# A change to a kernel

A Trainium2 kernel in Tile. Each change is traced through the code before it is run; then its result is given, and at the end why.

## The inputs

From the reference program:

~~~python
kernel_name = 'mk_gps_d1_gnn_r16_cd2c35'
~~~

The reference program's inputs, by name, type and shape:

~~~text
x: float32 [625, 1024]
src: int32 [20000]
dst: int32 [20000]
L0_gnn_W_self0: float32 [1024, 1024]
L0_gnn_W_neigh0: float32 [1024, 1024]
L0_gnn_b0: float32 [1024]
L0_gnn_W_self1: float32 [1024, 1024]
L0_gnn_W_neigh1: float32 [1024, 1024]
L0_gnn_b1: float32 [1024]
L0_mix_Wq: float32 [1024, 1024]
L0_mix_Wk: float32 [1024, 1024]
L0_mix_Wv: float32 [1024, 1024]
L0_mix_Wo: float32 [1024, 1024]
L0_mix_bo: float32 [1024]
L0_ffn_router_w: float32 [1024, 8]
L0_ffn_w1: float32 [8, 1024, 1024]
L0_ffn_w2: float32 [8, 1024, 1024]
L0_ffn_shared_gate_up: float32 [1024, 2048]
L0_ffn_shared_down: float32 [1024, 1024]
L0_ffn_shared_gate_w: float32 [1024, 1]
~~~

## The kernel

This version passes the check below. Lines that stand in the diff are not repeated here, as marked.

~~~python
from contextlib import ExitStack
import concourse.bass as bass
import concourse.tile as tile
from concourse import mybir
from concourse.bass import ds
from concourse._compat import with_exitstack
from concourse.masks import make_identity
F32 = mybir.dt.float32
F32R = mybir.dt.float32r
F16 = mybir.dt.float16
BF16 = mybir.dt.bfloat16
I32 = mybir.dt.int32
U32 = mybir.dt.uint32
AF = mybir.ActivationFunctionType
ALU = mybir.AluOpType
AX = mybir.AxisListType
N = 625
T = 125
NT = N // T
NP = N + 1
D = 1024
KT = D // 128
E = 20000
EC = E // T
GC = 32
HW = 313
NE = 8
CAP = 256
OVB = 6
ROWS = NE * CAP + OVB * 128
PARTS = ((0, 314), (314, 312))
EPS = 1e-5
MAGIC = 1.5 * 2.0 ** 23
@with_exitstack
def gps_layer(ctx: ExitStack, tc: tile.TileContext, x, src, dst,
              ws0, wn0, b0, ws1, wn1, b1, wq, wk, wv, wo, bo,
              router_w, w1, w2, sgu, sdown, sgw, out):
    nc = tc.nc
    const = ctx.enter_context(tc.tile_pool(name="const", bufs=1))
    big = ctx.enter_context(tc.tile_pool(name="big", bufs=6))
    wts = ctx.enter_context(tc.tile_pool(name="wts", bufs=3))
    tmp = ctx.enter_context(tc.tile_pool(name="tmp", bufs=3))
    small = ctx.enter_context(tc.tile_pool(name="small", bufs=4))
    psum = ctx.enter_context(tc.tile_pool(name="psum", bufs=8, space=bass.MemoryType.PSUM))
    dram = ctx.enter_context(tc.tile_pool(name="dram", bufs=1, space=bass.MemoryType.DRAM))
    def slot_t(name, dt=F32R):
        t = big.tile([128, KT, NP], dt, name=name, tag="big")
        return t
    def slot_n(name, dt=F32):
        t = big.tile([128, NT, D], dt, name=name, tag="big")
        return t
    def bank(name="ps"):
        return psum.tile([128, 512], F32, name=name, tag="ps")
    def split(srcap, hi, lo):
# ... lines 55 to 61 stand in the diff
        def add(self, ap):
            self.todo.append(ap)
# ... lines 64 to 78 stand in the diff
            lo = wts.tile([128, D], F32R, name="wlo", tag="wlo")
            split(r, hi, lo)
            b = ap.shape[2]
            return (hi.rearrange("p (a b) -> p a b", b=b), lo.rearrange("p (a b) -> p a b", b=b))
    st = Stream(3)
    def cols_ap(w, o):
# ... lines 85 to 90 stand in the diff
    def add_ts(w):
        for half in range(2):
# ... lines 93 to 100 stand in the diff
    add_ts(wn1)
    add_ts(ws1)
    for o in range(KT):
# ... lines 104 to 114 stand in the diff
                c = slice(t * T, (t + 1) * T)
                for k in range(2):
                    kt = 2 * u + k
                    f = first and kt == 0
                    s = last and kt == KT - 1
# ... lines 120 to 127 stand in the diff
                s = last and kt == KT - 1
# ... lines 129 to 134 stand in the diff
    nc.gpsimd.iota(iota, pattern=[[1, N]], base=0, channel_multiplier=0,
                   allow_small_or_imprecise_dtypes=True)
    ones = const.tile([128, 128], F32, name="ones")
    nc.vector.memset(ones, 1.0)
    eps = const.tile([128, 1], F32, name="eps")
    nc.vector.memset(eps, EPS)
    mid = const.tile([128, 1], F32, name="mid")
    nc.vector.memset(mid, -2000.0 / 4096.0)
    edges = const.tile([128, 2, EC], I32, name="edges")
    nc.sync.dma_start(edges[:T, 0, :], src.rearrange("(p c) -> p c", c=EC))
# ... lines 145 to 156 stand in the diff
            nc.vector.bn_stats(stt[:T, h, :], xt[:, h * 512:(h + 1) * 512])
        mv = small.tile([128, 2], F32, name="mv")
        nc.vector.bn_aggr(mv[:T], stt[:T])
        a = small.tile([128, 1], F32, name="lna")
        nc.vector.tensor_scalar(a[:T], mv[:T, 1:2], EPS, None, op0=ALU.add)
        y = small.tile([128, 1], F32, name="lny")
        nc.scalar.activation(y[:T], a[:T], AF.Sqrt)
        nc.vector.reciprocal(y[:T], y[:T])
        z = small.tile([128, 1], F32, name="lnz")
        nc.vector.scalar_tensor_tensor(z[:T], y[:T], y[:T, 0:1], a[:T], op0=ALU.mult, op1=ALU.mult)
        nc.vector.tensor_scalar(z[:T], z[:T], -0.5, 1.5, op0=ALU.mult, op1=ALU.add)
        nc.vector.tensor_mul(y[:T], y[:T], z[:T])
        nc.vector.tensor_scalar(yt, xt, mv[:T, 0:1], y[:T, 0:1], op0=ALU.subtract, op1=ALU.mult)
    def to_t(nat, t, hi, lo):
        for g in range(2):
            ps = bank("pst").rearrange("p (a b) -> p a b", b=128)
            for k in range(4):
                kt = 4 * g + k
                nc.tensor.transpose(ps[:, k, :T], nat[:, kt * 128:(kt + 1) * 128], ident[:T, :T])
            split(ps[:, :, :T], hi[:, 4 * g:4 * g + 4, t * T:(t + 1) * T],
                  lo[:, 4 * g:4 * g + 4, t * T:(t + 1) * T])
    def pad(*tiles):
        for t in tiles:
            nc.vector.memset(t[:, :, N:NP].bitcast(F32), 0.0)
    def recip(dsttile, a, scratch):
        nc.vector.reciprocal(dsttile, a)
        nc.vector.scalar_tensor_tensor(scratch, dsttile, -1.0, a, op0=ALU.mult, op1=ALU.mult)
        nc.vector.tensor_scalar(scratch, scratch, 2.0, None, op0=ALU.add)
        nc.vector.tensor_mul(dsttile, dsttile, scratch)
    xnh, xnl = slot_t("xnh"), slot_t("xnl")
    pad(xnh, xnl)
    for t in range(NT):
        xt = tmp.tile([128, D], F32, name="xt", tag="tmp")
        nc.sync.dma_start(xt[:T], x[t * T:(t + 1) * T, :])
        layernorm(xt[:T], xt[:T])
        to_t(xt[:T], t, xnh, xnl)
    at_ctx = ExitStack()
    atp = at_ctx.enter_context(tc.tile_pool(name="atp", bufs=1))
    ath = atp.tile([128, NT, NP], F32R, name="ath")
    atl = atp.tile([128, NT, NP], F32R, name="atl")
# ... lines 197 to 265 stand in the diff
    nc.gpsimd.memset(cbd, 0.0)
    for o in range(KT):
        ps = bank("psc")
        for t in range(NT):
            c = slice(o * 128, (o + 1) * 128)
            nc.tensor.matmul(ps[:, :128], knat[:T, t, c], vnat[:T, t, c], start=t == 0, stop=t == NT - 1)
# ... lines 272 to 296 stand in the diff
            n = min(n, N - c0)
            ps = bank("psa")
            nc.tensor.matmul(ps[:, :n], cbd[:, o, :], qt[:, o, c0:c0 + n], start=True, stop=True)
            split(ps[:, :n], aoh[:, o, c0:c0 + n], aol[:, o, c0:c0 + n])
    bsum = const.tile([128, D], F32, name="bsum", tag="shared")
    btmp = tmp.tile([128, D], F32, name="btmp", tag="tmp")
    nc.gpsimd.dma_start(bsum[:T], b1[None, :].to_broadcast([T, D]))
    nc.gpsimd.dma_start(btmp[:T], bo[None, :].to_broadcast([T, D]))
    nc.gpsimd.tensor_add(bsum[:T], bsum[:T], btmp[:T])
    accd = dram.tile([N, D], F32, name="accd")
    for half in range(2):
        hs = slice(half * 512, (half + 1) * 512)
        accs = [bank("pso") for _ in range(NT)]
        ts_half(aoh, aol, accs)
        for t in range(NT):
            xr = tmp.tile([128, 512], F32, name="xr", tag="tmp")
            nc.gpsimd.dma_start(xr[:T], x[t * T:(t + 1) * T, hs])
            nc.gpsimd.tensor_add(xr[:T], xr[:T], bsum[:T, hs])
            nc.vector.tensor_add(xr[:T], accs[t][:T, :], xr[:T])
            nc.gpsimd.dma_start(accd[t * T:(t + 1) * T, hs], xr[:T])
    xsd = dram.tile([ROWS, D], F32, name="xsd")
    ysd = dram.tile([ROWS, D], F32, name="ysd")
    zt = const.tile([128, 256], F32, name="zt")
    nc.gpsimd.memset(zt, 0.0)
    zrows = [(xsd, r) for r in range(0, ROWS, 256)] + [(ysd, r) for r in range(NE * CAP, ROWS, 256)]
    for buf, r in zrows:
        nc.gpsimd.dma_start(buf[r:r + 256, :].rearrange("(p a) (c d) -> p (a c) d", p=128, d=256),
                            zt[:, None, :].to_broadcast([128, 8, 256]))
    b0n = const.tile([KT, 128], F32, name="b0n")
    nc.gpsimd.dma_start(b0n, b0.rearrange("(k p) -> k p", p=128))
    b0t = const.tile([128, KT], F32, name="b0t")
    psb = bank("psb")
    nc.tensor.transpose(psb[:, :KT], b0n, ident[:KT, :KT])
    nc.vector.tensor_copy(b0t, psb[:, :KT])
    def neighbours(xh, xl, gh, gl):
        for half in range(2):
            hs = slice(half * 512, (half + 1) * 512)
            accs = [bank("psg") for _ in range(NT)]
            ts_half(xh, xl, accs)
            for t in range(NT):
                split(accs[t][:T, :], gh[:T, t, hs], gl[:T, t, hs])
    g0h, g0l = slot_n("g0h", F32R), slot_n("g0l", F32R)
    neighbours(xnh, xnl, g0h, g0l)
    hth, htl = slot_t("hth"), slot_t("htl")
    pad(hth, htl)
    for o in range(KT):
        accs = [bank("psh") for _ in PARTS]
        ws_tile(xnh, xnl, accs, PARTS, last=False)
        fo = slice(o * 128, (o + 1) * 128)
        for (c0, n), ps in zip(PARTS, accs):
            c = slice(c0, c0 + n)
            for s in range(NT):
                nc.tensor.matmul(ps[:, :n], g0h[:T, s, fo], ath[:T, s, c], start=False, stop=False)
                nc.tensor.matmul(ps[:, :n], g0h[:T, s, fo], atl[:T, s, c], start=False, stop=False)
                nc.tensor.matmul(ps[:, :n], g0l[:T, s, fo], ath[:T, s, c], start=False, stop=s == NT - 1)
            n = min(n, N - c0)
            c = slice(c0, c0 + n)
            hr = tmp.tile([128, 314], F32, name="hr", tag="tmp")
            nc.scalar.activation(hr[:, :n], ps[:, :n], AF.Relu, bias=b0t[:, o:o + 1])
            split(hr[:, :n], hth[:, o, c], htl[:, o, c])
    g1h, g1l = slot_n("g1h", F32R), slot_n("g1l", F32R)
    neighbours(hth, htl, g1h, g1l)
    x2 = slot_n("x2")
    for half in range(2):
        hs = slice(half * 512, (half + 1) * 512)
        accs = [bank("psx") for _ in range(NT)]
        ts_half(hth, htl, accs, last=False)
        for t in range(NT):
            c = slice(t * T, (t + 1) * T)
            ps = accs[t][:T, :]
            for s in range(NT):
                nc.tensor.matmul(ps, ath[:T, s, c], g1h[:T, s, hs], start=False, stop=False)
                nc.tensor.matmul(ps, atl[:T, s, c], g1h[:T, s, hs], start=False, stop=False)
                nc.tensor.matmul(ps, ath[:T, s, c], g1l[:T, s, hs], start=False, stop=s == NT - 1)
            nc.gpsimd.dma_start(x2[:T, t, hs], accd[c, hs])
            nc.vector.tensor_add(x2[:T, t, hs], ps, x2[:T, t, hs])
    at_ctx.close()
    xfh, xfl = slot_t("xfh"), slot_t("xfl")
    pad(xfh, xfl)
    late = ctx.enter_context(tc.tile_pool(name="late", bufs=1))
    rwf = late.tile([128, KT, 10], F32, name="rwf")
    nc.gpsimd.memset(rwf, 0.0)
    nc.gpsimd.dma_start(rwf[:, :, 0:NE], router_w.rearrange("(k p) e -> p k e", p=128))
    nc.gpsimd.dma_start(rwf[:, :, NE:NE + 1], sgw.rearrange("(k p) e -> p k e", p=128))
# ... lines 381 to 398 stand in the diff
    e256 = late.tile([128, NE], F32, name="e256")
    nc.vector.tensor_scalar(e256, it8, float(CAP), None, op0=ALU.mult)
    onesb = late.tile([128, 128], BF16, name="onesb")
    nc.vector.memset(onesb, 1.0)
    before = late.tile([128, 128], BF16, name="before")
    jp = late.tile([128, 128], F32, name="jp")
    nc.gpsimd.iota(jp, pattern=[[1, 128]], base=0, channel_multiplier=-1,
                   allow_small_or_imprecise_dtypes=True)
    nc.vector.tensor_scalar(before, jp, 0.0, None, op0=ALU.is_gt)
    def rt(name, *shape, dt=F32):
        return late.tile([128, *shape], dt, name=name)
    bc = lambda ap, n: ap[:, :, None].to_broadcast([T, NT, n])
    b8 = lambda ap: ap[:, None, :].to_broadcast([T, NT, NE])
    lg = rt("lg", NT, 10)
    nc.vector.tensor_copy(lg[:T], psr[:T])
    pm, pq, pscr = rt("pm", NT), rt("pq", NT), rt("pscr", NT)
    prob = rt("prob", NT, NE)
    nc.vector.reduce_max(pm[:T], lg[:T, :, :NE], axis=AX.X)
    nc.vector.tensor_tensor(prob[:T], lg[:T, :, :NE], bc(pm[:T], NE), op=ALU.subtract)
    nc.scalar.activation(prob[:T], prob[:T], AF.Exp)
    nc.vector.reduce_sum(pm[:T], prob[:T], axis=AX.X)
    recip(pq[:T], pm[:T], pscr[:T])
    nc.vector.tensor_tensor(prob[:T], prob[:T], bc(pq[:T], NE), op=ALU.mult)
    sg = rt("sg", NT)
    nc.scalar.activation(sg[:T], lg[:T, :, NE], AF.Sigmoid)
    top = rt("top", NT, 8)
    topi = rt("topi", NT, 8, dt=U32)
    for t in range(NT):
        nc.vector.max(top[:T, t, :], prob[:T, t, :])
        nc.vector.max_index(topi[:T, t, :], top[:T, t, :], prob[:T, t, :])
    tif = rt("tif", NT, 2)
    nc.vector.tensor_copy(tif[:T], topi[:T, :, 0:2])
    oh = [rt(f"oh{k}", NT, NE) for k in range(2)]
    for k in range(2):
        nc.vector.tensor_tensor(oh[k][:T], b8(it8[:T]), bc(tif[:T, :, k], NE), op=ALU.is_equal)
    hot = rt("hot", NT, NE, dt=BF16)
    nc.vector.tensor_add(hot[:T], oh[0][:T], oh[1][:T])
    psn = bank("psn").rearrange("p (t e) -> p t e", e=NE)
    for t in range(NT + 1):
        for s in range(min(t, NT)):
            nc.tensor.matmul(psn[:, t, :] if t == NT else psn[:T, t, :],
                             onesb[:T, :] if t == NT else onesb[:T, :T], hot[:T, s, :],
                             start=s == 0, stop=t == NT and s == NT - 1)
        if t < NT:
            nc.tensor.matmul(psn[:T, t, :], before[:T, :T], hot[:T, t, :], start=t == 0, stop=True)
    rk = rt("rk", NT + 1, NE)
    nc.vector.tensor_copy(rk[:T], psn[:T, :NT + 1, :])
    cnt = rk[:T, NT, :]
    ovn, ovt = rt("ovn", NE), rt("ovt", NE)
    nc.vector.tensor_scalar(ovn[:T], cnt, float(CAP), None, op0=ALU.is_gt)
    for m in range(1, 3):
        nc.vector.scalar_tensor_tensor(ovn[:T], cnt, float(CAP + 128 * m), ovn[:T], op0=ALU.is_gt, op1=ALU.add)
    ovb = rt("ovb", NE + 1)
    nc.vector.memset(ovb, 0.0)
    for e in range(NE):
        nc.vector.tensor_add(ovb[:T, e + 1:e + 2], ovb[:T, e:e + 1], ovn[:T, e:e + 1])
    nc.vector.tensor_scalar(ovt[:T], ovb[:T, :NE], 128.0, float(NE * CAP - CAP), op0=ALU.mult, op1=ALU.add)
    nc.vector.tensor_sub(ovt[:T], ovt[:T], e256[:T])
    sm, sl = rt("sm", NT, NE), rt("sl", NT, NE)
    nc.vector.tensor_scalar(sm[:T], rk[:T, :NT, :], float(CAP), None, op0=ALU.is_ge)
    nc.vector.tensor_tensor(sm[:T], sm[:T], b8(ovt[:T]), op=ALU.mult)
    nc.vector.tensor_add(sm[:T], sm[:T], rk[:T, :NT, :])
    nc.vector.tensor_tensor(sm[:T], sm[:T], b8(e256[:T]), op=ALU.add)
    slot = [rt(f"slot{k}", NT, dt=I32) for k in range(2)]
    slf = rt("slf", NT)
    for k in range(2):
        nc.vector.tensor_mul(sl[:T], sm[:T], oh[k][:T])
        nc.vector.reduce_sum(slf[:T], sl[:T], axis=AX.X)
        nc.vector.tensor_copy(slot[k][:T], slf[:T])
    oe, oi = rt("oe", OVB), rt("oi", OVB + 1, dt=I32)
    for j in range(OVB):
        nc.vector.tensor_scalar(ovn[:1], ovb[:1, 1:], float(j), None, op0=ALU.is_le)
        nc.vector.reduce_sum(oe[:1, j:j + 1], ovn[:1], axis=AX.X)
    nc.vector.tensor_scalar(oi[:1, :OVB], oe[:1], float(NE - 1), None, op0=ALU.min)
    nc.vector.tensor_copy(oi[:1, OVB:], ovb[:1, NE:])
    for t in range(NT):
# ... lines 475 to 518 stand in the diff
            for u in range(4):
                wh, wl = nxt()
                for b in range(blocks):
                    c = slice(b * 128, (b + 1) * 128)
                    for k in range(2):
                        kt = 2 * u + k
                        nc.tensor.matmul(accs[b], he[:, 0, kt, c], wh[:, k, :], start=kt == 0, stop=False)
                        nc.tensor.matmul(accs[b], he[:, 0, kt, c], wl[:, k, :], start=False, stop=False)
                        nc.tensor.matmul(accs[b], he[:, 1, kt, c], wh[:, k, :], start=False, stop=kt == KT - 1)
            for b in range(blocks):
# ... lines 529 to 554 stand in the diff
            nc.gpsimd.indirect_dma_start(
                out=ys[k][:T, t, :], out_offset=None, in_=ysd[:, :],
                in_offset=bass.IndirectOffsetOnAxis(ap=slot[k][:T, t:t + 1], axis=0))
    for half in range(2):
        hs = slice(half * 512, (half + 1) * 512)
        accs = [bank("psz") for _ in range(NT)]
        ts_half(sth, stl, accs)
        for t in range(NT):
            o = x2[:T, t, hs]
            for k in range(2):
                nc.vector.scalar_tensor_tensor(o, ys[k][:T, t, hs], top[:T, t, k:k + 1], o, op0=ALU.mult, op1=ALU.add)
            nc.vector.scalar_tensor_tensor(o, accs[t][:T, :], sg[:T, t:t + 1], o, op0=ALU.mult, op1=ALU.add)
            nc.sync.dma_start(out[t * T:(t + 1) * T, hs], o)
_INS = ['x', 'src', 'dst', 'L0_gnn_W_self0', 'L0_gnn_W_neigh0', 'L0_gnn_b0', 'L0_gnn_W_self1',
        'L0_gnn_W_neigh1', 'L0_gnn_b1', 'L0_mix_Wq', 'L0_mix_Wk', 'L0_mix_Wv', 'L0_mix_Wo', 'L0_mix_bo',
        'L0_ffn_router_w', 'L0_ffn_w1', 'L0_ffn_w2', 'L0_ffn_shared_gate_up', 'L0_ffn_shared_down',
        'L0_ffn_shared_gate_w']
_OUTS = [((N, D), 'float32')]
def kernel(**inputs):
    import numpy as _np
    import concourse.bacc as _bacc
    import concourse.tile as _tile
    from concourse import mybir as _mybir
    from concourse.bass_utils import run_bass_kernel_spmd as _run
    nc = _bacc.Bacc("TRN2", target_bir_lowering=False, num_devices=1)
    arrays, args = {}, []
    for name in _INS:
        a = _np.ascontiguousarray(inputs[name])
        arrays[f"in_{name}_dram"] = a
        args.append(nc.dram_tensor(f"in_{name}_dram", a.shape, _mybir.dt.from_np(a.dtype), kind="ExternalInput").ap())
    for i, (shape, dtype) in enumerate(_OUTS):
        dt = _mybir.dt.from_np(_np.dtype(dtype))
        args.append(nc.dram_tensor(f"out_{i}_dram", shape, dt, kind="ExternalOutput").ap())
    with _tile.TileContext(nc) as tc:
        gps_layer(tc, *args)
    r = _run(nc, [arrays], core_ids=[0])
    got = tuple(r.results[0][f"out_{i}_dram"] for i in range(len(_OUTS)))
    return got[0]
~~~

## The check

Each version is built for the chip and then run in the instruction-level simulator with its race detector on. The run must end, and the outputs must be finite and agree with the reference within bounds. A version can fail by a data race, a semaphore race, a deadlock, NaN or inf, wrong values, a read of memory that it has not written, or a refusal by the build. The simulator fills memory that was never written with NaN and refuses most reads of bytes that still belong to an earlier tile. Tile gives a tile its slot at its first write; tiles of one tag take their slots in the order in which the code first writes them, while other ready work may be reordered; a deadlock over slots is found when the kernel is built.

## Change 1, to the kernel above

~~~diff
--- before.py
+++ after.py
@@ -55,7 +55,8 @@
         nc.scalar.copy(hi, srcap)
         nc.vector.tensor_sub(lo, srcap, hi.bitcast(F32))
     class Stream:
-        def __init__(self, ahead):
+        def __init__(self, ahead, pool=wts, tag="wraw"):
+            self.pool, self.tag, self.ready = pool, tag, []
             self.todo, self.loaded, self.ahead, self.raw = [], 0, ahead, {}
             self.used = 0
             self.stop = None
@@ -64,15 +65,17 @@
         def load(self, upto):
             while self.loaded < min(upto, len(self.todo), self.stop or upto):
                 ap = self.todo[self.loaded]
-                r = wts.tile([128, D], F32, name="wraw", tag="wraw")
+                r = self.pool.tile([128, D], F32, name="wraw", tag=self.tag)
                 v = r.rearrange("p (a b) -> p a b", b=ap.shape[2])
                 nc.sync.dma_start(v, ap)
                 self.raw[self.loaded] = r
                 self.loaded += 1
         def next(self):
+            if self.ready:
+                return self.ready.pop(0)
             i = self.used
             self.used += 1
-            self.load(i + self.ahead)
+            self.load(max(i + self.ahead, i + 1))
             ap = self.todo[i]
             r = self.raw.pop(i)
             hi = wts.tile([128, D], F32R, name="whi", tag="whi")
@@ -85,6 +88,9 @@
         return w.rearrange("(k p) n -> p k n", p=128)[:, :, o * 128:(o + 1) * 128]
     def rows_ap(w, half, u):
         return w.rearrange("(k p) n -> p k n", p=128)[:, 2 * u:2 * u + 2, half * 512:(half + 1) * 512]
+    def pair_aps(w):
+        v = w.rearrange("(k p) n -> p k n", p=128)
+        return [v[:, 4 * g:4 * g + 4, q * 256:(q + 1) * 256] for q in range(4) for g in range(2)]
     def add_ws(w, base=0):
         for o in range(KT):
             st.add(cols_ap(w, base + o))
@@ -93,8 +99,8 @@
             for u in range(4):
                 st.add(rows_ap(w, half, u))
     add_ws(wk)
+    add_ts(wq)
     add_ts(wv)
-    add_ts(wq)
     add_ts(wo)
     add_ts(wn0)
     add_ws(ws0)
@@ -104,11 +110,12 @@
         st.add(cols_ap(sgu, o))
         st.add(cols_ap(sgu, KT + o))
     for e in range(NE):
-        add_ws(w1[e])
+        for a in pair_aps(w1[e]):
+            st.add(a)
         add_ts(w2[e])
     st.stop = len(st.todo)
     add_ts(sdown)
-    def ts_half(xh, xl, accs, first=True, last=True):
+    def ts_half(xh, xl, accs, first=True, last=True, step=None):
         for u in range(4):
             wh, wl = st.next()
             for t in range(NT):
@@ -120,8 +127,10 @@
                     nc.tensor.matmul(accs[t][:T, :], xh[:, kt, c], wh[:, k, :], start=f, stop=False)
                     nc.tensor.matmul(accs[t][:T, :], xh[:, kt, c], wl[:, k, :], start=False, stop=False)
                     nc.tensor.matmul(accs[t][:T, :], xl[:, kt, c], wh[:, k, :], start=False, stop=s)
-    def ws_tile(xh, xl, accs, parts, last=True):
-        wh, wl = st.next()
+            if step:
+                step(u)
+    def ws_tile(xh, xl, accs, parts, last=True, w=None, step=None):
+        wh, wl = w or st.next()
         for kt in range(KT):
             for (c0, n), ps in zip(parts, accs):
                 c = slice(c0, c0 + n)
@@ -129,6 +138,8 @@
                 nc.tensor.matmul(ps[:, :n], wh[:, kt, :], xh[:, kt, c], start=kt == 0, stop=False)
                 nc.tensor.matmul(ps[:, :n], wh[:, kt, :], xl[:, kt, c], start=False, stop=False)
                 nc.tensor.matmul(ps[:, :n], wl[:, kt, :], xh[:, kt, c], start=False, stop=s)
+            if step:
+                step()
     ident = const.tile([128, 128], F32, name="ident")
     make_identity(nc, ident)
     iota = const.tile([128, N], F16, name="iota")
@@ -145,12 +156,12 @@
     nc.sync.dma_start(edges[:T, 1, :], dst.rearrange("(p c) -> p c", c=EC))
     srcf = const.tile([128, EC], F32, name="srcf")
     dstf = const.tile([128, EC], F32, name="dstf")
-    dval = const.tile([128, EC], F32, name="dval")
+    sval = const.tile([128, EC], F32, name="sval")
     nc.vector.tensor_copy(srcf[:T], edges[:T, 0, :])
     nc.vector.tensor_copy(dstf[:T], edges[:T, 1, :])
-    nc.vector.tensor_scalar(dval[:T], dstf[:T], float(HW), None, op0=ALU.is_ge)
-    nc.vector.scalar_tensor_tensor(dstf[:T], dval[:T], -float(HW), dstf[:T], op0=ALU.mult, op1=ALU.add)
-    nc.vector.tensor_scalar(dval[:T], dval[:T], 4095.0, 1.0, op0=ALU.mult, op1=ALU.add)
+    nc.vector.tensor_scalar(sval[:T], srcf[:T], float(HW), None, op0=ALU.is_ge)
+    nc.vector.scalar_tensor_tensor(srcf[:T], sval[:T], -float(HW), srcf[:T], op0=ALU.mult, op1=ALU.add)
+    nc.vector.tensor_scalar(sval[:T], sval[:T], 4095.0, 1.0, op0=ALU.mult, op1=ALU.add)
     def layernorm(xt, yt):
         stt = small.tile([128, 2, 6], F32, name="bnst")
         for h in range(2):
@@ -197,69 +208,118 @@
     araw = slot_n("araw")
     NH = 10
     hotb = big.tile([128, NH, N + HW], F16, name="hotb", tag="big")
-    for g in range(EC // GC):
-        pa = [bank("pa") for _ in range(NT)]
-        for c in range(GC):
-            e = g * GC + c
-            ohs, ohd = hotb[:, e % NH, :N], hotb[:, e % NH, N:]
-            nc.vector.tensor_scalar(ohs[:T], iota[:T], srcf[:T, e:e + 1], None, op0=ALU.is_equal)
-            nc.vector.tensor_scalar(ohd[:T], iota[:T, :HW], dstf[:T, e:e + 1], dval[:T, e:e + 1],
-                                    op0=ALU.is_equal, op1=ALU.mult)
-            for s in range(NT):
-                nc.tensor.matmul(pa[s][:T, :HW], ohs[:T, s * T:(s + 1) * T], ohd[:T],
-                                 start=c == 0, stop=c == GC - 1)
-        for s in range(NT):
-            ct = tmp.tile([128, 2, HW], F32, name="ct", tag="tmp")
-            c1, c0 = ct[:T, 0, :], ct[:T, 1, :]
-            nc.scalar.activation(c1, pa[s][:T, :HW], AF.Identity, bias=mid[:T], scale=2.0 ** -12)
-            nc.gpsimd.tensor_scalar(c1, c1, MAGIC, MAGIC, op0=ALU.add, op1=ALU.subtract)
-            a0, a1 = araw[:T, s, :HW], araw[:T, s, HW:NP]
-            if g == 0:
-                nc.vector.scalar_tensor_tensor(a0, c1, -4096.0, pa[s][:T, :HW], op0=ALU.mult, op1=ALU.add)
-                nc.gpsimd.tensor_copy(a1, c1)
-            else:
-                nc.vector.scalar_tensor_tensor(c0, c1, -4096.0, pa[s][:T, :HW], op0=ALU.mult, op1=ALU.add)
-                nc.gpsimd.tensor_add(a0, a0, c0)
-                nc.gpsimd.tensor_add(a1, a1, c1)
-    dinv = tmp.tile([128, NP], F32, name="dinv", tag="tmp")
-    for c0, n in PARTS:
-        ps = bank("psd")
-        for s in range(NT):
-            nc.tensor.matmul(ps[:, :n], ones[:T, :], araw[:T, s, c0:c0 + n], start=s == 0, stop=s == NT - 1)
-        dg = tmp.tile([128, 2, 314], F32, name="dg", tag="tmp")
-        nc.vector.tensor_scalar(dg[:, 0, :n], ps[:, :n], 1.0, None, op0=ALU.max)
-        recip(dinv[:, c0:c0 + n], dg[:, 0, :n], dg[:, 1, :n])
-    for s in range(NT):
-        nc.vector.tensor_mul(araw[:T, s, :NP], araw[:T, s, :NP], dinv[:T])
-        split(araw[:T, s, :NP], ath[:T, s, :], atl[:T, s, :])
+    def count_edges():
+        for g in range(EC // GC):
+            pa = [bank("pa") for _ in range(NT)]
+            for c in range(GC):
+                e = g * GC + c
+                ohd, ohs = hotb[:, e % NH, :N], hotb[:, e % NH, N:]
+                nc.vector.tensor_scalar(ohd[:T], iota[:T], dstf[:T, e:e + 1], None, op0=ALU.is_equal)
+                nc.vector.tensor_scalar(ohs[:T], iota[:T, :HW], srcf[:T, e:e + 1], sval[:T, e:e + 1],
+                                        op0=ALU.is_equal, op1=ALU.mult)
+                for j in range(NT):
+                    nc.tensor.matmul(pa[j][:T, :HW], ohd[:T, j * T:(j + 1) * T], ohs[:T],
+                                     start=c == 0, stop=c == GC - 1)
+                if c < GC - 1:
+                    yield
+            for j in range(NT):
+                ct = tmp.tile([128, 2, HW], F32, name="ct", tag="tmp")
+                c1, c0 = ct[:T, 0, :], ct[:T, 1, :]
+                nc.scalar.activation(c1, pa[j][:T, :HW], AF.Identity, bias=mid[:T], scale=2.0 ** -12)
+                nc.gpsimd.tensor_scalar(c1, c1, MAGIC, MAGIC, op0=ALU.add, op1=ALU.subtract)
+                a0, a1 = araw[:T, j, :HW], araw[:T, j, HW:NP]
+                if g == 0:
+                    nc.vector.scalar_tensor_tensor(a0, c1, -4096.0, pa[j][:T, :HW], op0=ALU.mult, op1=ALU.add)
+                    nc.gpsimd.tensor_copy(a1, c1)
+                else:
+                    nc.vector.scalar_tensor_tensor(c0, c1, -4096.0, pa[j][:T, :HW], op0=ALU.mult, op1=ALU.add)
+                    nc.gpsimd.tensor_add(a0, a0, c0)
+                    nc.gpsimd.tensor_add(a1, a1, c1)
+            yield
+    edge_steps = count_edges()
+    todo = [0.0]
+    def edge_step():
+        todo[0] += EC / 64.0
+        while todo[0] >= 1.0:
+            todo[0] -= 1.0
+            next(edge_steps, None)
     knat = slot_n("knat")
     ksum = const.tile([128, KT], F32, name="ksum")
     krs = const.tile([128, KT], F32, name="krs")
     kscr = const.tile([128, KT], F32, name="kscr")
+    def keys_back(o, ke):
+        for t0, n in ((0, 3), (3, 2)):
+            ps = bank("pskt").rearrange("p (a b) -> p a b", b=128)
+            for t in range(n):
+                nc.tensor.transpose(ps[:T, t, :], ke[:, (t0 + t) * T:(t0 + t + 1) * T], ident)
+            nc.scalar.copy(knat[:T, t0:t0 + n, o * 128:(o + 1) * 128], ps[:T, :n, :])
+    kes = {}
+    kqb = big.tile([128, 8, 640], F32, name="kqb", tag="big")
     for o in range(KT):
         accs = [bank("psk") for _ in PARTS]
-        ws_tile(xnh, xnl, accs, PARTS)
+        ws_tile(xnh, xnl, accs, PARTS, step=edge_step)
         mx = small.tile([128, 4], F32, name="mx")
         for i, (c0, n) in enumerate(PARTS):
             nc.vector.reduce_max(mx[:, i:i + 1], accs[i][:, :min(n, N - c0)], axis=AX.X)
         nc.vector.tensor_scalar(mx[:, 2:3], mx[:, 0:1], mx[:, 1:2], -1.0, op0=ALU.max, op1=ALU.mult)
-        ke = tmp.tile([128, N], F32, name="ke", tag="tmp")
+        kes[o] = ke = kqb[:, o % 3, :N]
         for i, (c0, n) in enumerate(PARTS):
             n = min(n, N - c0)
             nc.scalar.activation(ke[:, c0:c0 + n], accs[i][:, :n], AF.Exp, bias=mx[:, 2:3],
                                  accum_out=mx[:, i:i + 1])
         nc.vector.tensor_add(ksum[:, o:o + 1], mx[:, 0:1], mx[:, 1:2])
-        for t0, n in ((0, 3), (3, 2)):
-            ps = bank("pskt").rearrange("p (a b) -> p a b", b=128)
-            for t in range(n):
-                nc.tensor.transpose(ps[:T, t, :], ke[:, (t0 + t) * T:(t0 + t + 1) * T], ident)
-            nc.vector.tensor_copy(knat[:T, t0:t0 + n, o * 128:(o + 1) * 128], ps[:T, :n, :])
+        if o:
+            keys_back(o - 1, kes[o - 1])
+    for _ in edge_steps:
+        pass
+    def adjacency():
+        for j in range(NT):
+            dg = small.tile([128, 4], F32, name="dg")
+            nc.vector.reduce_sum(dg[:T, 0:1], araw[:T, j, :N], axis=AX.X)
+            nc.vector.tensor_scalar(dg[:T, 1:2], dg[:T, 0:1], 1.0, None, op0=ALU.max)
+            recip(dg[:T, 2:3], dg[:T, 1:2], dg[:T, 3:4])
+            nc.vector.tensor_scalar(araw[:T, j, :N], araw[:T, j, :N], dg[:T, 2:3], None, op0=ALU.mult)
+            for s0, n in ((0, 3), (3, 2)):
+                ps = bank("psat").rearrange("p (a b) -> p a b", b=128)
+                for s in range(n):
+                    nc.tensor.transpose(ps[:T, s, :T], araw[:T, j, (s0 + s) * T:(s0 + s + 1) * T], ident[:T, :T])
+                c = slice(j * T, (j + 1) * T)
+                split(ps[:T, :n, :T], ath[:T, s0:s0 + n, c], atl[:T, s0:s0 + n, c])
+        for a in (ath, atl):
+            nc.vector.memset(a[:T, :, N:NP].bitcast(F32), 0.0)
+    qt = slot_t("qt", F32)
+    def queries_back(half, t, q):
+        qf = q.rearrange("p h d -> p (h d)")
+        pt = bank("psqt").rearrange("p (a b) -> p a b", b=128)
+        for k in range(4):
+            nc.tensor.transpose(pt[:, k, :T], qf[:T, k * 128:(k + 1) * 128], ident[:T, :T])
+        nc.scalar.copy(qt[:, 4 * half:4 * half + 4, t * T:(t + 1) * T], pt[:, :, :T])
+    def queries(half, accs):
+        for t in range(NT):
+            ps = accs[t][:T, :].rearrange("p (h d) -> p h d", d=64)
+            q = kqb[:, 3 + t, :512].rearrange("p (h d) -> p h d", d=64)
+            qm = small.tile([128, 3, 8], F32, name="qm")
+            nc.vector.reduce_max(qm[:T, 0, :], ps, axis=AX.X)
+            nc.vector.tensor_tensor(q[:T], ps, qm[:T, 0, :, None].to_broadcast([T, 8, 64]), op=ALU.subtract)
+            nc.scalar.activation(q[:T], q[:T], AF.Exp)
+            nc.vector.reduce_sum(qm[:T, 0, :], q[:T], axis=AX.X)
+            recip(qm[:T, 1, :], qm[:T, 0, :], qm[:T, 2, :])
+            nc.vector.tensor_tensor(q[:T], q[:T], qm[:T, 1, :, None].to_broadcast([T, 8, 64]), op=ALU.mult)
+            yield half, t, q
+    accs = [bank("psq") for _ in range(NT)]
+    ts_half(xnh, xnl, accs, step=lambda u: keys_back(KT - 1, kes[KT - 1]) if u == 0 else None)
+    back = iter(list(queries(0, accs)))
+    accs = [bank("psq") for _ in range(NT)]
+    ts_half(xnh, xnl, accs, step=lambda u: [queries_back(*a) for a in (next(back, None), next(back, None)) if a])
+    back = iter(list(queries(1, accs)))
+    adjacency()
     vnat = slot_n("vnat")
     for half in range(2):
         accs = [bank("psv") for _ in range(NT)]
-        ts_half(xnh, xnl, accs)
+        ts_half(xnh, xnl, accs, step=lambda u: [queries_back(*a) for a in (next(back, None), next(back, None)) if a])
         for t in range(NT):
-            nc.scalar.copy(vnat[:T, t, half * 512:(half + 1) * 512], accs[t][:T, :])
+            (nc.scalar.copy if t % 2 else nc.vector.tensor_copy)(
+                vnat[:T, t, half * 512:(half + 1) * 512], accs[t][:T, :])
     recip(krs, ksum, kscr)
     nc.vector.tensor_scalar(krs, krs, 0.125, None, op0=ALU.mult)
     cbd = const.tile([128, KT, 128], F32, name="cbd", tag="shared")
@@ -272,25 +332,6 @@
         for h in range(2):
             r = slice(h * 64, (h + 1) * 64)
             nc.vector.tensor_scalar(cbd[r, o, r], ps[r, r], krs[r, o:o + 1], None, op0=ALU.mult)
-    qt = slot_t("qt", F32)
-    for half in range(2):
-        accs = [bank("psq") for _ in range(NT)]
-        ts_half(xnh, xnl, accs)
-        for t in range(NT):
-            ps = accs[t][:T, :].rearrange("p (h d) -> p h d", d=64)
-            q = tmp.tile([128, 8, 64], F32, name="q", tag="tmp")
-            qm = small.tile([128, 3, 8], F32, name="qm")
-            nc.vector.reduce_max(qm[:T, 0, :], ps, axis=AX.X)
-            nc.vector.tensor_tensor(q[:T], ps, qm[:T, 0, :, None].to_broadcast([T, 8, 64]), op=ALU.subtract)
-            nc.scalar.activation(q[:T], q[:T], AF.Exp)
-            nc.vector.reduce_sum(qm[:T, 0, :], q[:T], axis=AX.X)
-            recip(qm[:T, 1, :], qm[:T, 0, :], qm[:T, 2, :])
-            nc.vector.tensor_tensor(q[:T], q[:T], qm[:T, 1, :, None].to_broadcast([T, 8, 64]), op=ALU.mult)
-            qf = q.rearrange("p h d -> p (h d)")
-            pt = bank("psqt").rearrange("p (a b) -> p a b", b=128)
-            for k in range(4):
-                nc.tensor.transpose(pt[:, k, :T], qf[:T, k * 128:(k + 1) * 128], ident[:T, :T])
-            nc.scalar.copy(qt[:, 4 * half:4 * half + 4, t * T:(t + 1) * T], pt[:, :, :T])
     aoh, aol = slot_t("aoh"), slot_t("aol")
     for o in range(KT):
         for c0, n in PARTS:
@@ -381,18 +422,37 @@
     rwh = late.tile([128, KT, 10], F32R, name="rwh")
     rwl = late.tile([128, KT, 10], F32R, name="rwl")
     split(rwf, rwh, rwl)
-    xf = []
+    xfn = slot_n("xfn")
+    sth = stl = None
     psr = bank("psr").rearrange("p (t e) -> p t e", t=NT + 3)[:, :NT, :10]
-    for t in range(NT):
-        xft = late.tile([128, D], F32, name=f"xf{t}")
-        xf.append(xft)
-        layernorm(x2[:T, t, :], xft[:T])
-        to_t(xft[:T], t, xfh, xfl)
+    def logits(t):
         c = slice(t * T, (t + 1) * T)
         for kt in range(KT):
             nc.tensor.matmul(psr[:T, t, :], xfh[:, kt, c], rwh[:, kt, :], start=kt == 0, stop=False)
             nc.tensor.matmul(psr[:T, t, :], xfh[:, kt, c], rwl[:, kt, :], start=False, stop=False)
             nc.tensor.matmul(psr[:T, t, :], xfl[:, kt, c], rwh[:, kt, :], start=False, stop=kt == KT - 1)
+    SPARTS = ((0, 3 * T - 1), (3 * T - 1, NP - 3 * T + 1))
+    def shared_mul(o, g, u):
+        for i, (c0, n) in enumerate(SPARTS):
+            n = min(n, N - c0)
+            sx = tmp.tile([128, 3 * T], F32, name="sgt", tag="tmp")
+            nc.scalar.activation(sx[:, :n], g[i][:, :n], AF.Silu)
+            nc.vector.tensor_mul(sx[:, :n], sx[:, :n], u[i][:, :n])
+            split(sx[:, :n], sth[:, o, c0:c0 + n], stl[:, o, c0:c0 + n])
+    for t in range(NT):
+        layernorm(x2[:T, t, :], xfn[:T, t, :])
+        to_t(xfn[:T, t, :], t, xfh, xfl)
+        if t == 2:
+            wg, wu = st.next(), st.next()
+            ga, up = [bank("psga")], [bank("psup")]
+            ws_tile(xfh, xfl, ga, SPARTS[:1], w=wg)
+            ws_tile(xfh, xfl, up, SPARTS[:1], w=wu)
+    ga.append(bank("psga"))
+    up.append(bank("psup"))
+    ws_tile(xfh, xfl, ga[1:], SPARTS[1:], w=wg)
+    ws_tile(xfh, xfl, up[1:], SPARTS[1:], w=wu)
+    for t in range(NT):
+        logits(t)
     it8 = late.tile([128, NE], F32, name="it8")
     nc.gpsimd.iota(it8, pattern=[[1, NE]], base=0, channel_multiplier=0,
                    allow_small_or_imprecise_dtypes=True)
@@ -475,44 +535,48 @@
         for k in range(2):
             nc.gpsimd.indirect_dma_start(
                 out=xsd[:, :], out_offset=bass.IndirectOffsetOnAxis(ap=slot[k][:T, t:t + 1], axis=0),
-                in_=xf[t][:T, :], in_offset=None)
+                in_=xfn[:T, t, :], in_offset=None)
     sth, stl = slot_t("sth"), slot_t("stl")
-    for o in range(KT):
-        ga = [bank("psga") for _ in PARTS]
-        ws_tile(xfh, xfl, ga, PARTS)
-        up = [bank("psup") for _ in PARTS]
-        ws_tile(xfh, xfl, up, PARTS)
-        for i, (c0, n) in enumerate(PARTS):
-            n = min(n, N - c0)
-            s = tmp.tile([128, 314], F32, name="sgt", tag="tmp")
-            nc.scalar.activation(s[:, :n], ga[i][:, :n], AF.Silu)
-            nc.vector.tensor_mul(s[:, :n], s[:, :n], up[i][:, :n])
-            split(s[:, :n], sth[:, o, c0:c0 + n], stl[:, o, c0:c0 + n])
-    def expert_in(row, blocks):
+    shared_mul(0, ga, up)
+    for o in range(1, KT):
+        ga = [bank("psga") for _ in SPARTS]
+        ws_tile(xfh, xfl, ga, SPARTS)
+        up = [bank("psup") for _ in SPARTS]
+        ws_tile(xfh, xfl, up, SPARTS)
+        shared_mul(o, ga, up)
+    def expert_load(row, blocks):
+        xb = late.tile([128, 2, D], F32, name="xb")
+        for b in range(blocks):
+            nc.gpsimd.dma_start(xb[:, b, :], xsd[ds(row + b * 128, 128), :])
+        return xb
+    def expert_in(xb, blocks):
         xs = big.tile([128, 2, KT, 128 * blocks], F32R, name="xs", tag="big")
         for b in range(blocks):
-            xb = tmp.tile([128, D], F32, name="xb", tag="tmp")
-            nc.gpsimd.dma_start(xb, xsd[ds(row + b * 128, 128), :])
             for g in range(2):
                 ps = bank("psxt").rearrange("p (a b) -> p a b", b=128)
                 for k in range(4):
-                    nc.tensor.transpose(ps[:, k, :], xb[:, (4 * g + k) * 128:(4 * g + k + 1) * 128], ident)
+                    nc.tensor.transpose(ps[:, k, :], xb[:, b, (4 * g + k) * 128:(4 * g + k + 1) * 128], ident)
                 split(ps, xs[:, 0, 4 * g:4 * g + 4, b * 128:(b + 1) * 128],
                       xs[:, 1, 4 * g:4 * g + 4, b * 128:(b + 1) * 128])
         return xs
-    def expert(row, blocks, xs, nxt):
+    def expert(row, blocks, xs, nxt, between=None):
         w = 128 * blocks
         he = big.tile([128, 2, KT, w], F32R, name="he", tag="big")
-        for o in range(KT):
-            ps = bank("pse")
-            wh, wl = nxt()
-            for kt in range(KT):
-                nc.tensor.matmul(ps[:, :w], wh[:, kt, :], xs[:, 0, kt, :], start=kt == 0, stop=False)
-                nc.tensor.matmul(ps[:, :w], wh[:, kt, :], xs[:, 1, kt, :], start=False, stop=False)
-                nc.tensor.matmul(ps[:, :w], wl[:, kt, :], xs[:, 0, kt, :], start=False, stop=kt == KT - 1)
-            s = tmp.tile([128, w], F32, name="set", tag="tmp")
-            nc.scalar.activation(s, ps[:, :w], AF.Silu)
-            split(s, he[:, 0, o, :], he[:, 1, o, :])
+        for q in range(KT // 2):
+            ps = bank("pse").rearrange("p (a b) -> p a b", a=2)
+            for g in range(2):
+                wh, wl = nxt()
+                for a in range(2):
+                    for k in range(4):
+                        kt = 4 * g + k
+                        c = slice(a * 128, (a + 1) * 128)
+                        nc.tensor.matmul(ps[:, a, :w], wh[:, k, c], xs[:, 0, kt, :], start=kt == 0, stop=False)
+                        nc.tensor.matmul(ps[:, a, :w], wh[:, k, c], xs[:, 1, kt, :], start=False, stop=False)
+                        nc.tensor.matmul(ps[:, a, :w], wl[:, k, c], xs[:, 0, kt, :], start=False, stop=kt == KT - 1)
+            s = tmp.tile([128, 2, w], F32, name="set", tag="tmp")
+            nc.scalar.activation(s, ps[:, :, :w], AF.Silu)
+            split(s, he[:, 0, 2 * q:2 * q + 2, :], he[:, 1, 2 * q:2 * q + 2, :])
+        r = between() if between else None
         for half in range(2):
             hs = slice(half * 512, (half + 1) * 512)
             accs = [bank("psy") for _ in range(blocks)]
@@ -529,26 +593,26 @@
                 y = tmp.tile([128, 512], F32, name="y", tag="tmp")
                 nc.vector.tensor_copy(y, accs[b])
                 nc.gpsimd.dma_start(ysd[ds(row + b * 128, 128), hs], y)
+        return r
+    xs = expert_in(expert_load(0, 2), 2)
     for e in range(NE):
-        xs = expert_in(e * CAP, 2)
-        expert(e * CAP, 2, xs, st.next)
+        last = e == NE - 1
+        xb = None if last else expert_load((e + 1) * CAP, 2)
+        xs = expert(e * CAP, 2, xs, st.next, None if last else lambda: expert_in(xb, 2))
     st.stop = None
+    st.load(st.used + 3)
+    st.ready = [st.next(), st.next()]
     n_over = nc.values_load(oi[0:1, OVB:OVB + 1], min_val=0, max_val=OVB)
     with tc.For_i(0, n_over, 1) as j:
         ej = nc.values_load(oi[0:1, ds(j, 1)], min_val=0, max_val=NE - 1)
         row = NE * CAP + j * 128
-        xs = expert_in(row, 1)
-        aps = []
-        for o in range(KT):
-            aps.append(w1[ds(ej, 1)].rearrange("e (k p) n -> p (e k) n", p=128)[:, :, o * 128:(o + 1) * 128])
+        ov = Stream(1, tag="tmp", pool=tmp)
+        for a in pair_aps(w1[ds(ej, 1)].rearrange("e k n -> (e k) n")):
+            ov.add(a)
         for half in range(2):
             for u in range(4):
-                aps.append(w2[ds(ej, 1)].rearrange("e (k p) n -> p (e k) n", p=128)
-                           [:, 2 * u:2 * u + 2, half * 512:(half + 1) * 512])
-        keep = (st.todo, st.loaded, st.used, st.raw)
-        st.todo, st.loaded, st.used, st.raw = aps, 0, 0, {}
-        expert(row, 1, xs, st.next)
-        st.todo, st.loaded, st.used, st.raw = keep
+                ov.add(rows_ap(w2[ds(ej, 1)].rearrange("e k n -> (e k) n"), half, u))
+        expert(row, 1, expert_in(expert_load(row, 1), 1), ov.next)
     ys = [slot_n(f"ys{k}") for k in range(2)]
     for t in range(NT):
         for k in range(2):
~~~

### Trace

1. Hunks in order.
- `Stream`: `pool`, `tag`, `ready`; `load(max(i + ahead, i + 1))`; `pair_aps` views [128, 4, 256].
- Weight order becomes wk, wq, wv; `w1[e]` added as pairs.
- `ts_half`, `ws_tile`: `step` callbacks, `w`.
- Edge coding moves from `dstf` to `srcf` (`sval`).
- `count_edges` generator interleaved with keys; tags ps, tmp, big (`kqb`); `adjacency`, `queries`, `queries_back` moved before `vnat`.
- `xfn` in tag big; first shared gate/up tile moved ahead of `logits`; four ps banks held across routing.
- Experts: `xb` in `late` (bufs=1); `pse` viewed as [128, 2, 256] with two groups; `between`.
- Overflow loop: `st.ready`, stream `ov` on tag tmp.

2. Do weights arrive in the order of use? Added: wk (8), wq (8), wv (8), wo. Consumed: eight `ws_tile` for keys, two `ts_half` for queries, two for `vnat`. Matches. The sgu pairs (o, KT+o) go to `wg, wu`, then to o = 1..7. Each expert takes 4 q × 2 g = 8 pairs in `pair_aps` order (q outer, g inner), then 8 of w2. Order is consistent.

3. Edge steps. `edge_step` adds 160/64 = 2.5 per call, 64 calls, 160 `next`s. Each group yields 31 + 1 = 32 times, five groups give 160. Each o covers 20 steps. The drain loop finishes the generator. `pa[j][d, s']` now holds destination d of tile j against folded source; `a0` is columns 0..312, `a1` columns 313..625; g == 0 writes both before any add. `reduce_sum` over `:N` gives the in-degree, the transposes give `ath[s_part, s, dst]`, the layout that `g0h[:T, s, fo], ath[:T, s, c]` needs. Column 625 comes from the memset on `a[:T, :, N:NP]`.

4. Tag ps (8 banks) in the key loop: 5 `pa` + 2 `psk` + 1 `pskt` = 8. Group 0 ends at step 32, inside o = 1 (steps 21–40); its readers `c1`, `a0` are issued before group 1's first matmul and depend on nothing later. At the end of o = 1: `pa` 5, `psk` 2, one spare for the first `pskt`; `psk(1)` is released by the Exp issued earlier. No cycle.

5. Tag ps in queries. First `ts_half`: 5 `psq` plus `pskt` one at a time. Second `ts_half`: three banks free, the rest freed by the `tensor_tensor` reads of `queries(0)`, written earlier in the code. `psqt` then takes one of three spare banks. `next(back)` twice per u: t = 0,1 | 2,3 | 4 | none, all five served. Rows `kqb[:, 3 + t]` are rewritten by `queries(1)` after those transposes in program order; `ke` rotates rows 0..2 and `keys_back(o - 1)` reads its row two trips before reuse.

6. Tag big (6 slots, 8 × 626 × 4 = 20032 B, 5 × 1024 × 4 = 20480 B; `kqb` 8 × 640 × 4 = 20480 B, no growth). Live in the key loop: xnh, xnl, araw, hotb, kqb, knat = 6. `qt` takes hotb's slot after the drain. `vnat` takes araw's after `adjacency`. `aoh` takes kqb's, `aol` knat's or vnat's after the `psc` matmuls. Later: x2, xfn, xfh, xfl, then sth, stl = 6; `xs` needs xfn released, which the scatters do; `he` takes xfh or xfl. In the expert loop: x2, sth, stl, xs(e), he(e), xs(e+1) = 6; `he(e+1)` takes xs(e)'s slot, whose readers are done. It fits exactly.

7. Early shared tile. `SPARTS[0]` = columns 0..373, inside tiles t ≤ 2 (0..374); `SPARTS[1]` = 374..625, 252 columns, column 625 from `pad`. Banks held: ga ×2, up ×2, psr, psn, with `pst` rotating: at most 7. `wg`, `wu` hold two of three whi slots until the second `ws_tile` pair, and no `next` falls between. `shared_mul` sees `sth` after reassignment, before its first call. `psr` groups run one t after another, so each `start` clears bits of finished groups only.

8. New `pse` bank. One tile [128, 512] fp32 = 2 KiB, a = 0 in columns 0..255, a = 1 in columns 256..511, all 128 partitions. Flag: `start=kt == 0` with `kt = 4 * g + k`. Running q = 0:
- g = 0, a = 0, kt 0..3: first matmul starts, clears the bank's bits, sets columns 0..255; partial sum over kt 0..3.
- g = 0, a = 1, k = 0: kt == 0 again, so `start` is true. Does it touch a = 0? The Trainium skill, "PSUM — Partial Sum Buffer", states that a starting matmul clears the written-bits of the whole 2 KiB bank on the quadrants it writes, and that a later non-starting matmul overwrites where the bit is clear. Bits of columns 0..255 are now clear.
- g = 1, a = 0, kt = 4: `start` false, bit clear, so `wh[:, 0, c] × xs[:, 0, 4, :]` overwrites; kt 0..3 are lost. kt 4..7 accumulate.
- g = 1, a = 1: bits set since its own start, full sum of 8.
The same page says matmuls start and complete in program order, so this sequence holds on every schedule. `he[:, :, 2q, :]` is Silu of half the contraction for every q and expert: half of the hidden units are wrong, finite, and flow through w2, `ysd`, `ys` into `out` weighted by `top`.

9. Remaining places. `xb` has one slot: `expert_load(e + 1)` waits for the transposes of the previous `expert_in`, issued earlier; the lambda is called within its own trip. `xsd` rows are zero-filled before the scatter.

10. `st.ready = [st.next(), st.next()]` before the loop. `st.load(used + 3)` loads sdown 0..2; the first `next` adds nothing, the second loads sdown 3 into the slot freed by the first split. Live across `For_i`: whi 2, wlo 2, wraw 2 (sdown 2, 3). Inside, `ov.next` allocates whi and wlo with one slot each: hi(n+1) waits for the matmuls of hi(n), which precede it in code. With `ahead` 1 raw tiles on tag tmp come one at a time beside `set` and `y`. Tag big: x2, sth, stl, xs, he = 5. Serial, yet no cycle on the printed lines; this is the tightest slot count. The lines closing `expert` and `late` sizing show shrinkage: five 4 KiB `xf` tiles go, an 8 KiB `xb` comes.

11. Weighing. Slot counts in steps 4, 6 and 10 are tight but close, so a build deadlock is only a possibility. The fault of step 8 is certain on every schedule, and on the chip it raises no error and yields finite numbers. The forecast is wrong values in `out` through the routed experts.

Verdict before the run: it gives wrong values (chance of passing: 5 in 100).

### Result

The version deadlocked.

~~~text
DeadlockException: Deadlock detected!
Tile wraw_10985 (needed by I-10986, InstDMACopy from kernel.py::70) is waiting for a slot of tag 'wraw' (without tag= or offset=, a tile's tag is its name) of pool 'wts' (bufs=3); all of that tag's slots are held by wraw_10418, wraw_10424, wraw_10949.
Tile whi_10491 (needed by I-10444, BassTileLoopBlock from kernel.py::606) is waiting for a slot of tag 'whi' (without tag= or offset=, a tile's tag is its name) of pool 'wts' (bufs=3); only 2 of that tag's slots are held (by whi_10420, whi_10426), but this control-flow block can't start until as many are free as its body uses.
If the tiles on a line above must be live at the same time, raise bufs= for their tag or give some of them another tag.
  line 652, in kernel: with _tile.TileContext(nc) as tc:
~~~

## Trying a fix

Step 10 counted two `whi` tiles across `For_i` and one for the body, and called it enough. The message says otherwise: `whi_10420` and `whi_10426`, from `st.ready = [st.next(), st.next()]`, hold two of three slots, and the block needing `whi_10491` cannot start with one free. The `wraw` line is its consequence: `wraw_10418` and `wraw_10424` are sdown 2 and 3, `wraw_10949` is sdown 4; `wraw_10985` waits for a split behind the loop. The `st.ready` line set it off and fills `wlo` alike. A repair must leave both split tags free. Raw prefetch may stay, since `ov` uses `tmp`; more `whi` buffers might merely raise the body's demand. Step 8's hidden `pse` fault also needs mending: one start and one stop for both column halves.

~~~diff
--- before.py
+++ after.py
@@ -571,7 +571,7 @@
                         kt = 4 * g + k
                         c = slice(a * 128, (a + 1) * 128)
-                        nc.tensor.matmul(ps[:, a, :w], wh[:, k, c], xs[:, 0, kt, :], start=kt == 0, stop=False)
+                        nc.tensor.matmul(ps[:, a, :w], wh[:, k, c], xs[:, 0, kt, :], start=kt == 0 and a == 0, stop=False)
                         nc.tensor.matmul(ps[:, a, :w], wh[:, k, c], xs[:, 1, kt, :], start=False, stop=False)
-                        nc.tensor.matmul(ps[:, a, :w], wl[:, k, c], xs[:, 0, kt, :], start=False, stop=kt == KT - 1)
+                        nc.tensor.matmul(ps[:, a, :w], wl[:, k, c], xs[:, 0, kt, :], start=False, stop=kt == KT - 1 and a == 1)
             s = tmp.tile([128, 2, w], F32, name="set", tag="tmp")
             nc.scalar.activation(s, ps[:, :, :w], AF.Silu)
@@ -602,5 +602,4 @@
     st.stop = None
     st.load(st.used + 3)
-    st.ready = [st.next(), st.next()]
     n_over = nc.values_load(oi[0:1, OVB:OVB + 1], min_val=0, max_val=OVB)
     with tc.For_i(0, n_over, 1) as j:
~~~

Three sdown raw tiles stay loaded across the loop, but its body takes none of `wraw`, and all three `whi` and `wlo` slots can be free when it starts. After it, each split releases a raw slot for the next load. In `pse`, the sole start clears the bank, so the second half first overwrites and then accumulates without erasing the first. The remaining risks are the body's demand on `tmp` or `big` and another hidden fault; neither patch adds space. Chance of passing: 82 in 100.

The patched version passed the check.

The run confirms that the build gets past the loop and the values agree; the patched version was not run on a chip. The patch cures the slot fault but gives up splitting two `sdown` chunks early; `self.ready` stays empty. No run tested the `pse` edits alone. "A repair must leave both split tags free" is too strong: moving the body's split tiles to other storage would also do.

## Why change 1 failed

The deciding rule comes from the message: where none of a tag's slots is already held by a tile that its body uses, a control-flow block starts only when as many of that tag's slots are free as its body uses. The number is not printed; one was too few, and the holders are last read after the block. Before the change, `st.stop` kept `sdown` unloaded through the expert loop, and no `load` or `next` touched it until `For_i` was over.

On a chip. The build stops while the instructions are being ordered, so no program exists and nothing reaches a chip.

The trace in hindsight. Step 10 reached the place and closed it wrongly. Its counts were right (whi 2, wlo 2, wraw 2), but it went on: "`ov.next` allocates whi and wlo with one slot each ... Serial, yet no cycle". It assumed without checking that a `For_i` body rotates through a single free slot as unrolled code does. The printed code showed the danger: the body makes 16 `whi` tiles per trip beside two that are last read after the loop.

Step 11 then rated the deadlock "only a possibility", though a build failure comes before any value is computed.

Step 8's reading, two interleaved groups in one `pse` bank, agrees with the Trainium skill, "PSUM — Partial Sum Buffer", but no run showed its wrong values. The patched version keeps one bank and opens it with a single start, so the second half's first matmul overwrites where the bits are clear and leaves the first half's bits set.

To carry over. When a change keeps tiles that the body does not use live across a `tc.For_i` or another control-flow block, check each tag that the body also allocates: if none of that tag's slots is already held by a tile the body uses, the block starts only when as many slots are free as its body uses, so one spare slot is then enough only if the body uses one.
